# A change to a kernel

A Trainium2 kernel in Tile. Each change is traced through the code before it is run; then its result is given, and at the end why.

## The inputs

From the reference program:

~~~python
kernel_name = 'mk_gnn_ffn_d4_gnn_r8_32a928'
~~~

The reference program's inputs, by name, type and shape:

~~~text
x: float32 [256, 768]
src: int32 [4096]
dst: int32 [4096]
edge_type_3: int32 [4096]
L0_gnn_query_embs: float32 [8, 64, 768]
L0_gnn_W_rel1: float32 [3, 768, 768]
L0_gnn_W_root1: float32 [768, 768]
L0_gnn_b1: float32 [768]
L0_gnn_W_rel2: float32 [3, 768, 768]
L0_gnn_W_root2: float32 [768, 768]
L0_gnn_b2: float32 [768]
L0_gnn_Wg: float32 [768, 1536]
L0_gnn_bg: float32 [768]
L0_gnn_Wq: float32 [768, 1536]
L0_gnn_bq: float32 [768]
L0_ffn_g1: float32 [768]
L0_ffn_b1: float32 [768]
L0_ffn_g2: float32 [768]
L0_ffn_b2: float32 [768]
L0_ffn_Wr: float32 [768]
L0_ffn_br: float32 []
L0_ffn_Wq: float32 [768, 768]
L0_ffn_bq: float32 [768]
L0_ffn_Wk: float32 [768, 768]
L0_ffn_bk: float32 [768]
L0_ffn_Wv: float32 [768, 768]
L0_ffn_bv: float32 [768]
L0_ffn_Wo: float32 [768, 768]
L0_ffn_bo: float32 [768]
L0_ffn_Wm: float32 [768, 768]
L0_ffn_bm: float32 [768]
L0_ffn_W1: float32 [768, 384]
L0_ffn_bf1: float32 [384]
L0_ffn_W2: float32 [384, 768]
L0_ffn_bf2: float32 [768]
L1_gnn_W1: float32 [768, 1024]
L1_gnn_a_src1: float32 [4, 256]
L1_gnn_a_dst1: float32 [4, 256]
L1_gnn_b1: float32 [1024]
L1_gnn_g1: float32 [1024]
L1_gnn_be1: float32 [1024]
L1_gnn_Wr1: float32 [768, 1024]
L1_gnn_br1: float32 [1024]
L1_gnn_W2: float32 [1024, 768]
L1_gnn_a_src2: float32 [1, 768]
L1_gnn_a_dst2: float32 [1, 768]
L1_gnn_b2: float32 [768]
L1_gnn_g2: float32 [768]
L1_gnn_be2: float32 [768]
L1_gnn_Wr2: float32 [1024, 768]
L1_gnn_br2: float32 [768]
L1_ffn_Wr: float32 [8, 768]
L1_ffn_Wi: float32 [8, 384, 768]
L1_ffn_bi: float32 [8, 384]
L1_ffn_Wo: float32 [8, 768, 384]
L1_ffn_bo: float32 [8, 768]
L2_gnn_W1: float32 [1024, 768]
L2_gnn_att_src1: float32 [8, 128]
L2_gnn_att_dst1: float32 [8, 128]
L2_gnn_b1: float32 [1024]
L2_gnn_W2: float32 [768, 1024]
L2_gnn_att_src2: float32 [1, 768]
L2_gnn_att_dst2: float32 [1, 768]
L2_gnn_b2: float32 [768]
L2_ffn_gate_w: float32 [8, 768]
L2_ffn_gate_b: float32 [8]
L2_ffn_W1: float32 [8, 768, 768]
L2_ffn_B1: float32 [8, 768]
L2_ffn_W3: float32 [8, 768, 768]
L2_ffn_B3: float32 [8, 768]
L2_ffn_W2: float32 [8, 384, 768]
L2_ffn_B2: float32 [8, 768]
L2_ffn_Ws1: float32 [768, 768]
L2_ffn_Bs1: float32 [768]
L2_ffn_Ws3: float32 [768, 768]
L2_ffn_Bs3: float32 [768]
L2_ffn_Ws2: float32 [384, 768]
L2_ffn_Bs2: float32 [768]
L3_gnn_W: float32 [64, 64]
L3_gnn_attn_l: float32 [1, 12, 64]
L3_gnn_attn_r: float32 [1, 12, 64]
L3_gnn_W_res: float32 [64, 64]
L3_ffn_W_qkv: float32 [2304, 768]
L3_ffn_b_qkv: float32 [2304]
L3_ffn_W_gate: float32 [8, 768]
L3_ffn_b_gate: float32 [8]
L3_ffn_A: float32 [8, 16, 768]
L3_ffn_B_lora: float32 [8, 2304, 16]
L3_ffn_W_proj: float32 [768, 768]
L3_ffn_b_proj: float32 [768]
~~~

## The kernel

This version passes the check below. Parts that the changes do not touch are left out, as marked.

~~~python
from contextlib import ExitStack
import concourse.bass as bass
import concourse.tile as tile
from concourse import mybir
from concourse._compat import with_exitstack
from concourse.masks import make_identity
F32 = mybir.dt.float32
BF16 = mybir.dt.bfloat16
F16 = mybir.dt.float16
I32 = mybir.dt.int32
AF = mybir.ActivationFunctionType
OP = mybir.AluOpType
AX = mybir.AxisListType
SP = mybir.EngineType.SP
UNCHECKED = dict(skip_runtime_bounds_check_because="made on the chip within its bounds")
P = 128
N = 256
NC = 2
D = 768
KD = D // P
NE = 4096
NREL = 3
NB, LQ = 8, 64
RING, PIECE = 8, 3 * D
# ... lines 25 to 35 left out
COL_AT = {}
# ... lines 37 to 41 left out
SMALL_AT = {}
# ... lines 43 to 47 left out
def graph_ffn_stack_kernel(ctx: ExitStack, tc: tile.TileContext, a: dict, out: bass.AP):
    nc = tc.nc
    const = ctx.enter_context(tc.tile_pool(name="const", bufs=1))
    small = ctx.enter_context(tc.tile_pool(name="small", bufs=2))
    wpool = ctx.enter_context(tc.tile_pool(name="weights", bufs=RING))
# ... lines 53 to 57 left out
    def bank(name="ps"):
        turn[0] += 1
        return one_bank(("al", "sd", "al", "qy")[turn[0] % 4], name)
# ... lines 61 to 63 left out
    def acc2(name="acc"):
        return psacc.tile([P, 2, 512], F32, tag="acc", name=name)
    def st(shape, name, dtype=F32, bufs=2):
        return small.tile(shape, dtype, tag=name, name=name, bufs=bufs)
    def load_piece(pool, src, name, tag="w", bufs=None):
        kc, M = src.shape[0] // P, src.shape[1]
        t = pool.tile([P, PIECE], F32, tag=tag, name=name, bufs=bufs)[:, :kc * M].rearrange("p (c n) -> p c n", c=kc)
        nc.sync.dma_start(t, src.rearrange("(c p) n -> p c n", p=P))
        return t
# ... lines 73 to 77 left out
    pin = tc.keep_in_program_order
    def mm_t(ps, w, lo, xT, kcs, start=True, stop=True, fixed=False):
# ... lines 80 to 83 left out
    def mm_n(acc, w, xT, kcs, c, m, stop=True):
# ... lines 85 to 101 left out
        at = COL_AT[name] + i
# ... lines 103 to 106 left out
    ident = const.tile([P, P], F32, name="ident")
# ... lines 108 to 121 left out
    def norm(src, dst, d, c, g=None, b=None, spread=None):
# ... lines 123 to 129 left out
    def turn_chunk(src, dst, kcs, c, func=AF.Copy):
# ... lines 131 to 140 left out
        own = v[:, :, :, None].to_broadcast([P, NC, n, n])
# ... lines 142 to 147 left out
        mask = st([P, NC, n], name)
        nc.vector.tensor_scalar(mask, rank, float(k), None, op0=OP.is_lt)
        return mask
    def softmax8(v):
        m = st([P, NC], "sm_m")
        nc.vector.tensor_reduce(m, v, AX.X, OP.max)
        nc.vector.tensor_tensor(v, v, m[:, :, None].to_broadcast([P, NC, 8]), OP.subtract)
        nc.scalar.activation(v, v, AF.Exp)
    def normalize8(v):
        s = st([P, NC], "sm_s")
        nc.vector.tensor_reduce(s, v, AX.X, OP.add)
        nc.vector.reciprocal(s, s)
        nc.vector.tensor_tensor(v, v, s[:, :, None].to_broadcast([P, NC, 8]), OP.mult)
# ... lines 161 to 163 left out
        ps = bank("ps_router")
# ... lines 165 to 218 left out
    def gat(pool, xl, H, C, a2, cnt, neg, clamp, post, by_pair, ready=None, spread=None, fill=None):
# ... lines 220 to 222 left out
        wide = min(C, half)
        spreads, zs, rs, pts, tps, accs, due = {}, {}, {}, {}, {}, {}, []
# ... lines 225 to 268 left out
        def mix(h, d):
            if d not in accs:
                accs[d] = acc2("gat_acc")
            for lo in range(h * C, (h + w) * C, wide):
                i, at, j = lo // half, lo % half, lo // C - h
# ... lines 274 to 286 left out
        for t in range(-2, n + 3):
            now, due = due, []
# ... lines 289 to 308 left out
    def scaled(dst, acc, r, C, H, hs, d, plus):
# ... lines 310 to 313 left out
        for h in hs:
            i, at, s = h * C // half, h * C % half, slice(h * C, (h + 1) * C)
# ... lines 316 to 327 left out
    held = ctx.enter_context(tc.tile_pool(name="keep", bufs=1, space=bass.MemoryType.DRAM))
    def bias_store(pool, name, n, w):
        at, m = COL_AT[name], w * 8 * n
        ps = bank("ps_b")
        nc.tensor.transpose(ps[:m, :P], cols[:, at:at + m], ident)
        turned = pool.tile([m, P], F32, name=f"b_turned{n}")
# ... lines 334 to 337 left out
    def bias_load(pool, out, stored, n, w):
        full = pool.tile([72, w, n * P], F32, name=f"b_full{n}")
# ... lines 340 to 355 left out
    kept = held.tile([P, NC, N], F32, name="kept")
    dram = rel_ctx.enter_context(tc.tile_pool(name="dram", bufs=2, space=bass.MemoryType.DRAM))
    with tc.tile_pool(name="g0", bufs=1) as g0, tc.tile_pool(name="g0t", bufs=2) as g0t, \
            tc.tile_pool(name="g0s", bufs=3) as g0s, tc.tile_pool(name="g0w", bufs=5) as g0w:
# ... lines 360 to 364 left out
        xn = wtile("xn", (NC, D))
# ... lines 366 to 388 left out
        with tc.tile_pool(name="graph", bufs=1) as gp, tc.tile_pool(name="onehot", bufs=5) as oh:
# ... lines 390 to 401 left out
            accs = [acc2(f"cnt_acc{s}") for s in range(NC)]
            last = NE // P - 1
# ... lines 404 to 491 left out
        def node_terms(w, hT, c, i):
# ... lines 493 to 499 left out
            def place(parts):
                rows = dram.tile([P, 3, 384], BF16, tag="rows", name="hg_rows")
# ... lines 502 to 534 left out
        def blend(hT, qiT, nT, qy, c):
            cs = slice(c * P, (c + 1) * P)
            als = []
            def take():
                for i in range(2):
                    als.append(g0s.tile([P, 576], F32, tag="stg", name="al")[:, :384])
                    pin(nc.scalar.copy(als[i], al_ps[c][i]))
            first, gap = (3, 9) if c == 0 else (2, 1)
            later(1, take)
            for t in range(3):
                ks = slice(t * 2, t * 2 + 2)
                at = 256 if c == 0 or t != 1 else 0
# ... lines 547 to 561 left out
                def mix(th=th, old=old, new=new, sg=sg):
# ... lines 563 to 588 left out
        for layer in range(2):
# ... lines 590 to 593 left out
            gT = feature_tile("gT")
# ... lines 595 to 638 left out
            def total(b, f, g):
# ... lines 640 to 644 left out
            waiting, before = [], None
            for n, (b, f) in enumerate(units):
                q = qT[:, f, b * LQ:(b + 1) * LQ]
                if n % 3 == 2:
                    at = (n // 3) % 4 * LQ
# ... lines 650 to 652 left out
                if n % 3 != 2:
                    pin(nc.gpsimd.tensor_tensor(g, g, q[:, None, :].to_broadcast([P, NPB, LQ]), OP.mult))
                    waiting.append((b, f, g))
# ... lines 656 to 662 left out
                before = late[1]
# ... lines 664 to 667 left out
            hT, more = nT, []
            if layer == 0:
# ... lines 670 to 672 left out
                more = [(r, c, i) for c in range(NC) for r in range(NREL) for i in range(2)]
# ... lines 674 to 687 left out
    rows = ctx.enter_context(tc.tile_pool(name="rows", bufs=5))
    masks = ctx.enter_context(tc.tile_pool(name="masks", bufs=1))
# ... lines 690 to 692 left out
    cnt1 = masks.tile([P, NC, N], F32, name="cnt1")
    neg1 = masks.tile([P, NC, N], F32, name="neg1")
    def wide(name):
        return masks.tile([P, 2048], F32, tag="wide", name=name)
    def normed():
        return wide("xn")[:, :NC * D].rearrange("p (c d) -> p c d", c=NC)
    def row(name):
        src = a[name]
        t = rows.tile([P, 1024], F32, tag="row", name="row")[:, :src.shape[0]]
        nc.gpsimd.dma_start(t, src.partition_broadcast(P))
        return t
    with tc.tile_pool(name="f0", bufs=4) as f0, tc.tile_pool(name="f0t", bufs=5) as f0t, \
            tc.tile_pool(name="f0a", bufs=3) as f0a:
# ... lines 706 to 719 left out
        before = f0a.tile([P, NC, N], F32, name="before", bufs=1)
# ... lines 721 to 724 left out
        ps = bank("ps_score")[:, :N]
# ... lines 726 to 728 left out
        at = SMALL_AT["L0_ffn_br"]
        nc.scalar.activation(sc, ps, AF.Sigmoid, bias=smalls[:, at:at + 1])
        own = f0a.tile([P, NC], F32, name="own", bufs=1)
        mask = f0a.tile([P, NC], F32, name="mask", bufs=1)
# ... lines 733 to 744 left out
        nc.vector.tensor_scalar(keep, mask, top, None, op0=OP.is_ge)
        nc.vector.tensor_scalar(mask, mask, top, None, op0=OP.is_lt)
# ... lines 747 to 750 left out
        nc.vector.tensor_scalar(wcol, own, tot, None, op0=OP.mult)
        ps = bank("ps_pool")
# ... lines 753 to 787 left out
        bo = row("L0_ffn_bo")
# ... lines 789 to 798 left out
        accs = []
# ... lines 800 to 820 left out
        xn = normed()
# ... lines 822 to 826 left out
    def plan(tiles):
        base, room, jump, more = [0] * 8, [0] * 8, [0] * 8, []
        for u, parts in enumerate(tiles):
            at = u * P
            for r, first, n in parts:
                if first == 0:
                    base[r] = at
                assert base[r] + first == at
                room[r] += n
                at += n
        for r in range(8):
            if room[r] < min(N, 2 * N // (r + 1)):
                jump[r] = (len(tiles) + len(more)) * P - room[r] - base[r]
                more.append(r)
        return base, room, jump, more
    def ranked(pool, mask):
        def tmp(shape, name, dtype=F32):
            return pool.tile(shape, dtype, name=name)
        ps = bank("ps_pos")
        for c in range(NC):
            for q in range(c + 1):
                pin(nc.tensor.matmul(ps[:, c * 8:(c + 1) * 8], upper if q == c else ones, mask[:, q, :],
                                     start=q == 0, stop=q == c))
        for q in range(NC):
            pin(nc.tensor.matmul(ps[:, 16:24], ones, mask[:, q, :], start=q == 0, stop=q == NC - 1))
        known = tmp([P, 24], "known")
        nc.vector.tensor_copy(known, ps[:, :24])
        total = known[:, 16:24]
        gt, eq = tmp([P, 8, 8], "rank_gt"), tmp([P, 8, 8], "rank_eq")
        other = total[:, None, :].to_broadcast([P, 8, 8])
        own = total[:, :, None].to_broadcast([P, 8, 8])
        nc.vector.tensor_tensor(gt, other, own, OP.is_gt)
        nc.vector.tensor_tensor(eq, other, own, OP.is_equal)
        nc.vector.tensor_tensor(eq, eq, tri, OP.mult)
        nc.vector.tensor_tensor(gt, gt, eq, OP.add)
        rank = tmp([P, 8], "rank")
        nc.vector.tensor_reduce(rank, gt, AX.X, OP.add)
        is_r = tmp([P, 8, 8], "is_r")
        nc.vector.scalar_tensor_tensor(is_r, rank[:, None, :].to_broadcast([P, 8, 8]), float(P),
                                       by_128[:, :, None].to_broadcast([P, 8, 8]), op0=OP.mult, op1=OP.is_equal)
        nc.vector.tensor_tensor(gt, is_r, by_128[:, None, :].to_broadcast([P, 8, 8]), OP.mult)
        nc.vector.tensor_reduce(rank, gt, AX.X, OP.add)
        who = tmp([P, 8], "who", I32)
        nc.vector.tensor_scalar(who, rank, 1.0 / P, None, op0=OP.mult)
        return known[:, :16].rearrange("p (c e) -> p c e", c=NC), total, is_r, who
    def dispatch(pool, plan_t, mask, before, total, is_r):
        def tmp(shape, name, dtype=F32):
            return pool.tile(shape, dtype, name=name)
        q = tmp([P, 3, 8, 8], "of_rank")
        for i in range(3):
            nc.vector.tensor_tensor(q[:, i], is_r.rearrange("p r e -> p e r"),
# ... lines 878 to 883 stand in the diff
        nc.vector.tensor_tensor(v, v, jump, OP.mult)
        nc.vector.tensor_tensor(v, v, base, OP.add)
        nc.vector.tensor_tensor(v, v, before, OP.add)
        lo, hi = tmp([P, NC, 8], "row_lo"), tmp([P, NC, 8], "row_hi")
        nc.vector.scalar_tensor_tensor(lo, mask, -8192.0, v, op0=OP.mult, op1=OP.add)
        nc.vector.scalar_tensor_tensor(hi, mask, 8192.0, v, op0=OP.mult, op1=OP.add)
        ends = tmp([P, NC, 2], "row_ends")
        nc.vector.tensor_reduce(ends[:, :, 0], lo, AX.X, OP.min)
        nc.vector.tensor_reduce(ends[:, :, 1], hi, AX.X, OP.max)
# ... lines 893 to 919 stand in the diff
            for j in range(2):
                nc.vector.tensor_scalar(hot[:, c * 2 + j, :], count_up[:, :n * P], float(first), places[:, c, j:j + 1],
                                        op0=OP.add, op1=OP.is_equal)
        ps = bank("ps_slot")
        for u in range(n):
            for q in range(4):
                pin(nc.tensor.matmul(ps[:, u:u + 1], hot[:, q, u * P:(u + 1) * P], token[:, q // 2:q // 2 + 1],
                                     start=q == 0, stop=q == 3))
        slots = pool.tile([P, n], I32, name=name)
        nc.vector.tensor_copy(slots, ps[:, :n])
        return slots
    def down_t(acc, gT, w, c, cwT, b):
        for i in range(2):
            for k in range(3):
# ... lines 934 to 940 stand in the diff
        t = pool.tile([P, KD, P], F32, name=name)
        for k in range(0, KD, 3):
# ... lines 943 to 948 stand in the diff
        at = 0
        for r, _, n in parts:
            pin(nc.tensor.matmul(ps[at:at + n, :], xT[:, k, at:at + n], ws[r](k, lo, hi), start=start, stop=stop))
            at += n
    def down_tile(gT, ws, parts, y):
        for i in range(2):
            ps = bank("ps_y")[:, :384]
            for k in range(3):
                by_parts(ps, parts, gT, k, ws, i * 384, (i + 1) * 384, k == 0, k == 2)
# ... lines 958 to 969 stand in the diff
    sel = moe.tile([72, 8], F32, name="sel")
    b13 = moe.tile([72, 2, D], BF16, name="b13_rows")
    bi = moe.tile([72, 1, 384], BF16, name="bi_rows")
    def pick(pool, is_e, parts):
        t = pool.tile([72, P], BF16, name="own")
        at = 0
        for r, _, n in parts:
            nc.vector.tensor_copy(t[:, at:at + n], is_e[:, r:r + 1].to_broadcast([72, n]))
            at += n
        return t
    def turned(pool, g):
        gT = pool.tile([P, 3, P], F32, name="g_turned")
        ps = bank("ps_g")[:, :384].rearrange("p (k n) -> p k n", k=3)
        for k in range(3):
            pin(nc.tensor.transpose(ps[:, k, :], g[:, k * P:(k + 1) * P], ident))
        nc.scalar.copy(gT, ps)
        return gT
# ... lines 987 to 993 stand in the diff
        loaded, freed, rings, at = {}, set(), {"w": [None] * (RING - len(held_by_others)) + held_by_others}, [0]
        freed.add(None)
        def pump():
            while at[0] < len(pieces):
                key, ring, bufs, load = pieces[at[0]]
                keys = rings.setdefault(ring, [])
                if len(keys) >= bufs and keys[len(keys) - bufs] not in freed:
                    return
                loaded[key] = load()
                keys.append(key)
                at[0] += 1
        def done(*keys):
            freed.update(keys)
            pump()
        return loaded, pump, done
    TILES1 = [[(0, 0, 128)], [(0, 128, 64), (7, 0, 64)], *[[(r, 0, 128)] for r in range(1, 5)], [(5, 0, 64), (6, 0, 64)]]
    TILES2 = [[(0, 0, 128)], [(0, 128, 64), (7, 0, 64)], [(1, 0, 128)], [(3, 0, 64), (4, 0, 64)], [(2, 0, 128)],
              [(5, 0, 64), (6, 0, 64)]]
    plans = [moe.tile([P, 3, 8], F32, name=f"plan{i}") for i in range(2)]
    results = [held.tile([len(t) + len(plan(t)[3]), P, D], F32, name=f"ys{i}") for i, t in enumerate((TILES1, TILES2))]
    upper = moe.tile([P, P], F32, name="upper")
    ones = moe.tile([P, P], F32, name="ones")
    count_up = moe.tile([P, 7 * P], F16, name="count_up")
    token = moe.tile([P, NC], BF16, name="token")
    by_128 = moe.tile([P, 8], F32, name="by_128")
    def constants(pool):
# ... lines 1020 to 1026 stand in the diff
                    if r == 0 or value != values[r - 1]:
                        nc.gpsimd.memset(plans[i][:, j, r:], float(value))
        nc.vector.memset(sel, 0.0)
        for g in range(3):
            r = slice(g * 32, g * 32 + 8)
            nc.vector.tensor_copy(sel[r], ident[r, g * 32:g * 32 + 8])
        nc.vector.memset(ones, 1.0)
        up_i = pool.tile([P, 7 * P], I32, name="up_i")
        nc.gpsimd.iota(up_i, pattern=[[1, 7 * P]], base=0, channel_multiplier=0)
        nc.vector.tensor_copy(count_up, up_i)
        tok_i = pool.tile([P, NC], I32, name="tok_i")
        nc.gpsimd.iota(tok_i, pattern=[[P, NC]], base=0, channel_multiplier=1)
        nc.vector.tensor_copy(token, tok_i)
        by_i = pool.tile([P, 8], I32, name="by_i")
        nc.gpsimd.iota(by_i, pattern=[[P, 8]], base=0, channel_multiplier=0)
        nc.vector.tensor_copy(by_128, by_i)
        at_i = pool.tile([P, P], I32, name="at_i")
        nc.gpsimd.iota(at_i, pattern=[[1, P]], base=0, channel_multiplier=-1)
        nc.vector.tensor_scalar(upper, at_i, 0.0, None, op0=OP.is_gt)
    with tc.tile_pool(name="g1", bufs=1) as g1, tc.tile_pool(name="g1a", bufs=2) as g1a:
# ... lines 1047 to 1049 left out
        turn_chunk(xn, h0T, KD, 0)
        turn_chunk(xn, h0T, KD, 1)
# ... lines 1052 to 1059 left out
        for c in range(NC):
            acc = acc2("xl_acc")
            mm_n(acc, w, h0T, KD, c, hc)
            for i in range(2):
                nc.scalar.copy(xl[:, c, i * 512:(i + 1) * 512], acc[:, i, :])
# ... lines 1065 to 1079 left out
        gat(g1a, xl, 4, 256, a2, cnt1, neg1, OP.add, post, False, fill=fill,
            ready=lambda h: dots(g1a, a2, xl, 1, 4, 256, (asrc, adst), (h, h + 1)))
# ... lines 1082 to 1086 left out
        asrc, adst, b2 = row("L1_gnn_a_src2"), row("L1_gnn_a_dst2"), row("L1_gnn_b2")
# ... lines 1088 to 1099 left out
        h2 = g1.tile([P, NC, D], F32, name="h2")
# ... lines 1101 to 1113 left out
        def post(d, hs, acc, rs):
            scaled(h2, acc, rs, D, 1, hs, d, b2)
            norm(h2, h2, D, d, g_row, b_row)
            nc.vector.tensor_tensor(x[:, d, :], x[:, d, :], h2[:, d, :], OP.add)
        gat(g1a, xl2, 1, D, a2, cnt1, neg1, OP.add, post, False, fill=fill,
# ... lines 1119 to 1121 left out
        xn = normed()
        for c in range(NC):
            norm(x, xn, D, c)
    def add_acc(acc, c):
        nc.vector.tensor_tensor(halves(x[:, c, :]), acc[:, :, :384], halves(x[:, c, :]), OP.add)
    def weights_t(pool, cw, n, name):
        cwT = pool.tile([n, N], F32, name=name)
        nc.vector.memset(cwT, 1.0)
        ps = bank("ps_cw")
        for c in range(NC):
            nc.tensor.transpose(ps[:8, c * P:(c + 1) * P], cw[:, c, :], ident)
        nc.vector.tensor_copy(cwT[:8, :], ps[:8, :N])
        return cwT
    with tc.tile_pool(name="f1", bufs=1) as f1, tc.tile_pool(name="f1a", bufs=2) as f1a:
        table = held.tile([N, D], F32, name="table1")
        nc.gpsimd.dma_start(table.rearrange("(c p) d -> p c d", p=P), xn)
        xT = f1.tile([P, KD, N], F32, name="xT2")
        for c in range(NC):
            turn_chunk(xn, xT, KD, c)
        bo = f1.tile([8, D], F32, name="bo1")
        nc.gpsimd.dma_start(bo, a["L1_ffn_bo"])
        cw = router(xT, a["L1_ffn_WrT"])
        mask = rank_mask(cw, 8, 2, "mask8")
        before, total, is_r, who = ranked(f1, mask)
        def load(r, kind):
            if kind == "wi":
                index[r] = nth(who, r)
            return load_piece(wpool, a["L1_ffn_WiT" if kind == "wi" else "L1_ffn_WoT"][index[r]], kind)
# ... lines 1150 to 1162 stand in the diff
        ys = results[0]
        def take(index):
            xg = gathered("xg")
            take_rows(xg, table, index)
            return xg
        def views(parts, kind):
            return {r: (lambda k, lo, hi, t=loaded[r, kind]: t[:, k, lo:hi]) for r, _, _ in parts}
        def up(xgT, parts, own):
            ps = acc2("up_acc")[:, 0, :384]
            pin(nc.tensor.matmul(ps, own, bi[:, 0, :], start=True, stop=False))
            ws = views(parts, "wi")
            for k in range(KD):
                by_parts(ps, parts, xgT, k, ws, 0, 384, False, k == KD - 1)
            g = f1a.tile([P, 384], F32, name="g1")
            nc.scalar.activation(g, ps, AF.Gelu)
            return g
        last_use = {}
        for u, parts in enumerate(TILES1):
            for r, _, _ in parts:
# ... lines 1182 to 1212 stand in the diff
            for j, r in enumerate(more):
                parts = [(r, 0, P)]
                for kind in ("wi", "wo"):
# ... lines 1216 to 1222 stand in the diff
        xT = g2.tile([P, 8, N], F32, tag="t", name="xT3")[:, :KD, :]
        w = load_w(a["L2_gnn_W1T"], "w_g3")
        xl = g2.tile([P, NC, hc], F32, tag="l", name="xl3")
        asrc, adst, b1 = row("L2_gnn_att_src1"), row("L2_gnn_att_dst1"), row("L2_gnn_b1")
        a2 = st([P, 2, NC, 8], "gat_a8")
        for c in range(NC):
            turn_chunk(xn, xT, KD, c)
        for c in range(NC):
            acc = acc2("xl3_acc")
            mm_n(acc, w, xT, KD, c, hc)
            for i in range(2):
                nc.scalar.copy(xl[:, c, i * 512:(i + 1) * 512], acc[:, i, :])
# ... lines 1235 to 1244 left out
        asrc, adst, b2 = row("L2_gnn_att_src2"), row("L2_gnn_att_dst2"), row("L2_gnn_b2")
# ... lines 1246 to 1249 left out
        for c in range(NC):
            nc.gpsimd.tensor_tensor(x[:, c, :], x[:, c, :], b2, OP.add)
        for c in range(NC):
            acc = acc2("xl4_acc")
            mm_n(acc, w, h1T, 8, c, D)
            nc.scalar.copy(halves(xl2[:, c, :]), acc[:, :, :384])
            if c == 0:
                dots(g2a, a2, xl2, 0, 1, D, (asrc, adst), (0,))
        xn = normed()
        def post(d, hs, acc, rs):
            scaled(x, acc, rs, D, 1, hs, d, x[:, d, :])
            norm(x, xn, D, d)
        gat(g2a, xl2, 1, D, a2, cnt, neg, OP.add, post, False,
            ready=lambda h: dots(g2a, a2, xl2, 1, 1, D, (asrc, adst), (0,)))
    with tc.tile_pool(name="f2", bufs=1) as f2, tc.tile_pool(name="f2a", bufs=2) as f2a:
        table = held.tile([N, D], F32, name="table2")
        nc.gpsimd.dma_start(table.rearrange("(c p) d -> p c d", p=P), xn)
        xT = f2.tile([P, KD, N], F32, name="xT4")
        for c in range(NC):
            turn_chunk(xn, xT, KD, c)
        b2 = f2.tile([9, D], F32, name="b2")
        nc.gpsimd.dma_start(b2[0:8, :], a["L2_ffn_B2"])
        nc.gpsimd.dma_start(b2[8:9, :], a["L2_ffn_Bs2"].partition_broadcast(1))
        cw = router(xT, a["L2_ffn_gate_wT"])
        def up(o, w1, w3, xT, n, b1, b3, gT):
            p1, p3 = (bank(f"ps_e{i}")[:, :2 * n].rearrange("p (k n) -> p k n", k=2) for i in range(2))
            for ps, w in ((p1, w1), (p3, w3)):
                for j in range(2):
                    mm_t(ps[:, j, :], w, j * 384 + o * P, xT, KD, fixed=True)
            h = f2a.tile([P, 2, 384], F32, tag="h2", name="hsw")[:, :, :n]
            for j in range(2):
                nc.scalar.activation(h[:, j, :], p1[:, j, :], AF.Identity, bias=b1(j * 3 + o))
            for j in range(2):
                nc.vector.scalar_tensor_tensor(h[:, j, :], p3[:, j, :], b3(j * 3 + o), h[:, j, :],
                                               op0=OP.add, op1=OP.mult)
            nc.vector.tensor_scalar(h[:, 0, :], h[:, 0, :], 7.0, None, op0=OP.min)
            nc.vector.tensor_scalar(h[:, 1, :], h[:, 1, :], 7.0, -7.0, op0=OP.min, op1=OP.max)
            sgm = f2a.tile([P, 384], F32, tag="sgm2", name="sgm")[:, :n]
            nc.scalar.activation(sgm, h[:, 0, :], AF.Sigmoid, scale=1.702)
            nc.vector.scalar_tensor_tensor(gT[:, o, :], h[:, 1, :], 1.0, h[:, 0, :], op0=OP.add, op1=OP.mult)
            nc.vector.tensor_tensor(gT[:, o, :], gT[:, o, :], sgm, OP.mult)
        ws = [load_w(a[n], "w_s") for n in ("L2_ffn_Ws1", "L2_ffn_Ws3")]
        gs = f2.tile([P, 3, N], F32, name="gs")
        def up_shared(o):
            up(o, *ws, xT, N, lambda i: col("L2_ffn_Bs1", i), lambda i: col("L2_ffn_Bs3", i), gs)
        softmax8(cw)
        normalize8(cw)
        at = SMALL_AT["L2_ffn_gate_b"]
        s8 = st([P, NC, 8], "s8")
        nc.vector.tensor_tensor(s8, cw, smalls[:, None, at:at + 8].to_broadcast([P, NC, 8]), OP.add)
        sg = st([P, NC, 4], "sg")
        nc.vector.tensor_reduce(sg, s8.rearrange("p c (g j) -> p c g j", g=4), AX.X, OP.add)
        gm = rank_mask(sg, 4, 2, "mask4")
        gneg = st([P, NC, 4], "gneg")
        nc.vector.tensor_scalar(gneg, gm, 1.0, BIG, op0=OP.subtract, op1=OP.mult)
        s4 = s8.rearrange("p c (g j) -> p (c g) j", g=4)
        for t, op in ((gm, OP.mult), (gneg, OP.add)):
            nc.vector.tensor_tensor(s4, s4, t.rearrange("p c g -> p (c g)")[:, :, None].to_broadcast([P, NC * 4, 2]), op)
# ... lines 1308 to 1315 stand in the diff
                index[r] = nth(who, r)
            src = a[f"L2_ffn_W{kind[0]}"][index[r]]
# ... lines 1318 to 1324 stand in the diff
                for r, first, _ in parts:
                    if first == 0:
                        pieces.append(((r, kind), *(("d", DOWN) if kind == "2" else ("w", RING)),
# ... lines 1328 to 1338 stand in the diff
        ys = results[1]
        def take(index):
            xg = gathered("xg")
            take_rows(xg, table, index)
            return xg
        last_use = {}
        for u, parts in enumerate(TILES2):
            for r, _, _ in parts:
                last_use[r] = u
        def free(u, kind):
            done(*[(r, kind) for r, _, _ in TILES2[u] if last_use[r] == u])
        def views(parts, kind):
            if kind == "2":
                return {r: (lambda k, lo, hi, t=loaded[r, kind]: t[:, k, lo:hi]) for r, _, _ in parts}
            return {r: (lambda k, lo, hi, r=r: loaded[r, f"{kind}{k // 3}"][:, k % 3, lo:hi]) for r, _, _ in parts}
        def up_tile(acc, xgT, parts, n, own, ks, u=None):
            if ks[0] == 0:
                for i in range(2):
                    pin(nc.tensor.matmul(acc[:, i, :384], own, b13[:, n, i * 384:(i + 1) * 384], start=True, stop=False))
            ws = views(parts, "13"[n])
            for k in ks:
                for i in range(2):
                    by_parts(acc[:, i, :384], parts, xgT, k, ws, i * 384, (i + 1) * 384, False, k == KD - 1)
                if k % 3 == 2 and u is not None:
                    free(u, f"{'13'[n]}{k // 3}")
        def gated(acc, h):
            nc.vector.tensor_tensor(h, acc[:, :, :384], h, OP.mult)
            nc.vector.tensor_scalar(h[:, 0, :], h[:, 0, :], 7.0, None, op0=OP.min)
            sgm = f2a.tile([P, 384], F32, tag="sgm2", name="sgm2")
            nc.scalar.activation(sgm, h[:, 0, :], AF.Sigmoid, scale=1.702)
            nc.vector.tensor_scalar(h[:, 1, :], h[:, 1, :], 7.0, -7.0, op0=OP.min, op1=OP.max)
            nc.vector.scalar_tensor_tensor(h[:, 1, :], h[:, 1, :], 1.0, h[:, 0, :], op0=OP.add, op1=OP.mult)
            nc.vector.tensor_tensor(sgm, h[:, 1, :], sgm, OP.mult)
            return sgm
        def first_factor(acc):
# ... lines 1374 to 1396 stand in the diff
            if last is not None:
                finish(f2a, ys[u - 1], gT, views(TILES2[u - 1], "2"), TILES2[u - 1])
# ... lines 1399 to 1429 stand in the diff
        for i, n in enumerate(("L3_gnn_WT", "L3_gnn_WresT")):
            for j in range(2):
                nc.scalar.dma_start(bd[j * 64:(j + 1) * 64, i, j * 64:(j + 1) * 64], a[n])
        own = g3.tile([P, KD, 2, 2], F32, name="own3")
        nc.vector.memset(own, 0.0)
        for i, n in enumerate(("L3_gnn_attn_l", "L3_gnn_attn_r")):
            r = row(n)
            for j in range(2):
# ... lines 1438 to 1441 left out
                nc.vector.tensor_reduce(own[js, :, i, j], t[js], AX.X, OP.add)
        xT = g3.tile([P, KD, N], F32, name="xT5")
        for c in range(NC):
            turn_chunk(xn, xT, KD, c)
        a2 = st([P, 2, NC, 12], "gat_a12")
        ps = bank("ps_a2")
        for c in range(NC):
            for k in range(KD):
                nc.tensor.matmul(ps[:, c * 24 + k * 4:c * 24 + k * 4 + 4], xT[:, k, c * P:(c + 1) * P],
                                 own[:, k].rearrange("p w j -> p (w j)"), start=True, stop=True)
# ... lines 1452 to 1457 left out
        def piece():
            i, c = pieces.pop(0)
            acc = acc2("ft_acc")
# ... lines 1461 to 1463 left out
            pin(nc.scalar.copy(halves((ft, res)[i][:, c, :]), acc[:, :, :384]))
        def spread(h, w, ps):
            for j in range(w):
                pin(nc.tensor.matmul(ps[:, j, :], own[:, h // 2, 0, j:j + 1].to_broadcast([P, P]), xT[:, h // 2, :],
# ... lines 1468 to 1471 left out
        last_xn = normed()
# ... lines 1473 to 1478 left out
        gat(g3a, ft, 12, 64, a2, cnt, neg, OP.max, post, True, spread=spread)
        xn = last_xn
    with tc.tile_pool(name="f3", bufs=1) as f3, tc.tile_pool(name="f3a", bufs=3) as f3a:
# ... lines 1482 to 1487 left out
        cw = router(xT, a["L3_ffn_W_gateT"])
        at = SMALL_AT["L3_ffn_b_gate"]
# ... lines 1490 to 1492 left out
        mask = rank_mask(cw, 8, 2, "mask8")
# ... lines 1494 to 1496 left out
        ps = bank("ps_ad").rearrange("p (c n) -> p c n", c=4)
# ... lines 1498 to 1505 left out
        ps = bank("ps_adT")[:, :N]
# ... lines 1507 to 1601 left out
~~~

## The check

Each version is built for the chip and then run in the instruction-level simulator with its race detector on. The run must end, and the outputs must be finite and agree with the reference within bounds. A version can fail by a data race, a semaphore race, a deadlock, NaN or inf, wrong values, a read of memory that it has not written, or a refusal by the build. The simulator fills memory that was never written with NaN and refuses most reads of bytes that still belong to an earlier tile. Tile gives a tile its slot at its first write; tiles of one tag take their slots in the order in which the code first writes them, while other ready work may be reordered; a deadlock over slots is found when the kernel is built.

## Change 1, to the kernel above

~~~diff
--- before.py
+++ after.py
@@ -878,6 +878,12 @@
                                     plan_t[:, i, None, :].to_broadcast([P, 8, 8]), OP.mult)
         of = tmp([P, 3, 8], "of_expert")
         nc.vector.tensor_reduce(of, q, AX.X, OP.add)
+        full = tmp([P, 8], "over_e")
+        nc.vector.tensor_tensor(full, total, of[:, 1], OP.is_gt)
+        any_f = tmp([P, 1], "over_f")
+        nc.vector.tensor_reduce(any_f, full, AX.X, OP.max)
+        over = tmp([P, 1], "over", I32)
+        nc.vector.tensor_copy(over, any_f)
         base, room, jump = (of[:, i, None, :].to_broadcast([P, NC, 8]) for i in range(3))
         v = tmp([P, NC, 8], "row_v")
         nc.vector.tensor_tensor(v, before, room, OP.is_ge)
@@ -893,27 +899,38 @@
         places = tmp([P, NC, 2], "places")
         nc.vector.tensor_scalar(places[:, :, 0], ends[:, :, 0], 8192.0, None, op0=OP.add)
         nc.vector.tensor_scalar(places[:, :, 1], ends[:, :, 1], -8192.0, None, op0=OP.add)
-        def rest(cw):
-            rows = tmp([P, NC, 2], "rows", I32)
-            nc.vector.tensor_copy(rows, places)
+        def rest(cw, last):
             weights = tmp([P, NC, 2], "row_w")
             for i, t in enumerate((lo, hi)):
                 nc.vector.tensor_tensor(t, t, ends[:, :, i, None].to_broadcast([P, NC, 8]), OP.is_equal)
                 nc.vector.tensor_tensor(t, t, cw, OP.mult)
                 nc.vector.tensor_reduce(weights[:, :, i], t, AX.X, OP.add)
-            full = tmp([P, 8], "over_e")
-            nc.vector.tensor_tensor(full, total, of[:, 1], OP.is_gt)
-            any_f = tmp([P, 1], "over_f")
-            nc.vector.tensor_reduce(any_f, full, AX.X, OP.max)
-            over = tmp([P, 1], "over", I32)
-            nc.vector.tensor_copy(over, any_f)
-            return rows, weights, over
+            rel = tmp([P, NC, 2], "row_rel")
+            nc.vector.tensor_scalar(rel, places, float(last * P), None, op0=OP.subtract)
+            mix = neg1.rearrange("p c (j n) -> p c j n", j=2)
+            for c in range(NC):
+                for j in range(2):
+                    nc.vector.tensor_scalar(mix[:, c, j, :], count_up[:, :P], rel[:, c, j:j + 1], weights[:, c, j:j + 1],
+                                            op0=OP.is_equal, op1=OP.mult)
+            nc.vector.tensor_tensor(mix[:, :, 0, :], mix[:, :, 0, :], mix[:, :, 1, :], OP.add)
+            ps = bank("ps_mix")[:, :N]
+            for c in range(NC):
+                nc.tensor.transpose(ps[:, c * P:(c + 1) * P], mix[:, c, 0, :], ident)
+            mixT = cnt1[:, 0, :]
+            nc.scalar.copy(mixT, ps)
+            kept = tmp([P, NC, 2], "row_kept")
+            nc.vector.tensor_scalar(kept, rel, 0.0, None, op0=OP.is_lt)
+            nc.vector.scalar_tensor_tensor(kept, rel, float(P), kept, op0=OP.is_ge, op1=OP.add)
+            nc.vector.tensor_tensor(weights, weights, kept, OP.mult)
+            rows = tmp([P, NC, 2], "rows", I32)
+            nc.vector.tensor_tensor(rows, places, kept, OP.mult)
+            return rows, weights, mixT
         is_e = tmp([72, 8], "is_e", BF16)
         t = tmp([72, 8, 8], "is_e8")
         nc.vector.tensor_tensor(t, is_r[:72], sel[:, None, :].to_broadcast([72, 8, 8]), OP.mult)
         with nc.allow_low_precision("sums of one 1 and seven 0"):
             nc.vector.tensor_reduce(is_e, t, AX.X, OP.add)
-        return places, is_e, rest
+        return places, is_e, over, rest
     def find(pool, places, first, n, name):
         hot = wide("hot").bitcast(BF16).rearrange("p (q m) -> p q m", q=4)[:, :, :n * P]
         for c in range(NC):
@@ -934,7 +951,7 @@
                 pin(nc.tensor.matmul(acc[:, i, :384], gT[:, k, c * P:(c + 1) * P], w(k, i * 384, (i + 1) * 384),
                                      start=k == 0, stop=False))
             pin(nc.tensor.matmul(acc[:, i, :384], cwT[:, c * P:(c + 1) * P], b[:, i * 384:(i + 1) * 384],
-                                 start=False, stop=True))
+                                 start=False, stop=False))
     def take_rows(dst, table, index):
         nc.gpsimd.indirect_dma_start(dst, None, table, bass.IndirectOffsetOnAxis(index, 0))
     def tile_t(pool, xg, name):
@@ -943,6 +960,21 @@
             ps = bank("ps_xg")[:, :384].rearrange("p (k n) -> p k n", k=3)
             for j in range(3):
                 pin(nc.tensor.transpose(ps[:, j, :], xg[:, (k + j) * P:(k + j + 1) * P], ident))
+            nc.scalar.copy(t[:, k:k + 3, :], ps)
+        return t
+    def first_rows(pool, places, name):
+        at = pool.tile([P, NC, P], F32, name="first_at")
+        for c in range(NC):
+            nc.vector.tensor_scalar(at[:, c, :], count_up[:, :P], places[:, c, 0:1], None, op0=OP.is_equal)
+            nc.vector.scalar_tensor_tensor(at[:, c, :], count_up[:, :P], places[:, c, 1:2], at[:, c, :],
+                                           op0=OP.is_equal, op1=OP.add)
+        t = pool.tile([P, KD, P], F32, name=name)
+        for k in range(0, KD, 3):
+            ps = bank("ps_xg")[:, :384].rearrange("p (k n) -> p k n", k=3)
+            for j in range(3):
+                for c in range(NC):
+                    pin(nc.tensor.matmul(ps[:, j, :], xn[:, c, (k + j) * P:(k + j + 1) * P], at[:, c, :],
+                                         start=c == 0, stop=c == NC - 1))
             nc.scalar.copy(t[:, k:k + 3, :], ps)
         return t
     def by_parts(ps, parts, xT, k, ws, lo, hi, start, stop):
@@ -958,12 +990,18 @@
             nc.scalar.copy(y[:, i * 384:(i + 1) * 384], ps)
     def add_rows(gathered, ys, rows, weights):
         table = ys.rearrange("u p d -> (u p) d")
-        xn = normed()
         for c in range(NC):
             for j in range(2):
                 y = gathered("yg")
                 take_rows(y, table, rows[:, c, j:j + 1])
                 nc.vector.scalar_tensor_tensor(x[:, c, :], y, weights[:, c, j:j + 1], x[:, c, :], op0=OP.mult, op1=OP.add)
+    def end_tiles(accs, y, mixT):
+        xn = normed()
+        for c in range(NC):
+            for i in range(2):
+                pin(nc.tensor.matmul(accs[c][:, i, :384], mixT[:, c * P:(c + 1) * P], y[:, i * 384:(i + 1) * 384],
+                                     start=False, stop=True))
+            add_acc(accs[c], c)
             norm(x, xn, D, c)
         return xn
     moe = ctx.enter_context(tc.tile_pool(name="moe", bufs=1))
@@ -987,7 +1025,9 @@
     def finish(pool, to, gT, ws, parts):
         y = pool.tile([P, D], F32, tag="y", name="y")
         down_tile(gT, ws, parts, y)
-        nc.scalar.dma_start(to, y)
+        if to is not None:
+            nc.scalar.dma_start(to, y)
+        return y
     def nth(who, r):
         return nc.values_load(who[0:1, r:r + 1], [SP], min_val=0, max_val=7, **UNCHECKED)
     def stream(pieces, held_by_others):
@@ -1020,7 +1060,7 @@
         zero = pool.tile([P, D], F32, name="zero")
         nc.gpsimd.memset(zero, 0.0)
         for i, tiles in enumerate((TILES1, TILES2)):
-            more = results[i][len(tiles):]
+            more = results[i][len(tiles) - 1:]
             nc.gpsimd.dma_start(more.rearrange("u p d -> p u d"), zero[:, None, :].to_broadcast([P, more.shape[0], D]))
             for j, values in enumerate(plan(tiles)[:3]):
                 for r, value in enumerate(values):
@@ -1150,13 +1190,7 @@
         index = {}
         loaded, pump, done = stream([((r, kind), "w", RING, lambda r=r, kind=kind: load(r, kind)) for parts in TILES1
                                      for kind in ("wi", "wo") for r, first, _ in parts if first == 0], [])
-        pump()
-        places, is_e, rest = dispatch(f1, plans[0], mask, before, total, is_r)
-        slots = find(f1, places, 0, len(TILES1), "slots1")
-        softmax8(cw)
-        nc.vector.tensor_tensor(cw, cw, mask, OP.mult)
-        normalize8(cw)
-        cwT = weights_t(f1, cw, 8, "cwT1")
+        places, is_e, over, rest = dispatch(f1, plans[0], mask, before, total, is_r)
         more = plan(TILES1)[3]
         def gathered(name):
             return f1a.tile([P, D], F32, tag="rows", name=name, bufs=4)
@@ -1182,31 +1216,7 @@
                 last_use[r] = u
         def free(u, kind):
             done(*[(r, kind) for r, _, _ in TILES1[u] if last_use[r] == u])
-        xg = take(slots[:, 0:1])
-        rows1, w1s, over = rest(cw)
-        xgT = tile_t(f1a, xg, "xgT")
-        last = None
-        for u, parts in enumerate(TILES1):
-            now = xgT
-            if u + 1 < len(TILES1):
-                xg = take(slots[:, u + 1:u + 2])
-            g = up(now, parts, pick(f1a, is_e, parts))
-            free(u, "wi")
-            if last is not None:
-                gT = turned(f1a, last)
-            if u + 1 < len(TILES1):
-                xgT = tile_t(f1a, xg, "xgT")
-            if last is not None:
-                finish(f1a, ys[u - 1], gT, views(TILES1[u - 1], "wo"), TILES1[u - 1])
-                free(u - 1, "wo")
-            last = g
-        finish(f1a, ys[u], turned(f1a, last), views(parts, "wo"), parts)
-        for c in range(NC):
-            acc = acc2("moe_acc")
-            for i in range(2):
-                pin(nc.tensor.matmul(acc[:, i, :384], cwT[:, c * P:(c + 1) * P], bo[:, i * 384:(i + 1) * 384],
-                                     start=True, stop=True))
-            add_acc(acc, c)
+        xgT = first_rows(f1, places, "first_xgT")
         count = nc.values_load(over[0:1, 0:1], min_val=0, max_val=1, **UNCHECKED)
         with tc.If(count > 0, preferred_fallthrough_block=False):
             slots = find(f1, places, len(TILES1) * P, len(more), "slots1_more")
@@ -1216,7 +1226,40 @@
                     loaded[r, kind] = load(r, kind)
                 g = up(tile_t(f1a, take(slots[:, j:j + 1]), "xgT"), parts, pick(f1a, is_e, parts))
                 finish(f1a, ys[len(TILES1) + j], turned(f1a, g), views(parts, "wo"), parts)
-        xn = add_rows(gathered, ys, rows1, w1s)
+            index.clear()
+        pump()
+        slots = find(f1, places, P, len(TILES1) - 1, "slots1")
+        softmax8(cw)
+        nc.vector.tensor_tensor(cw, cw, mask, OP.mult)
+        normalize8(cw)
+        cwT = weights_t(f1, cw, 8, "cwT1")
+        end = len(TILES1) - 1
+        last = None
+        for u, parts in enumerate(TILES1):
+            now = xgT
+            if u < end:
+                xg = take(slots[:, u:u + 1])
+            if u == 0:
+                rows1, w1s, mixT = rest(cw, end)
+            g = up(now, parts, pick(f1a, is_e, parts))
+            free(u, "wi")
+            if last is not None:
+                gT = turned(f1a, last)
+            if u < end:
+                xgT = tile_t(f1a, xg, "xgT")
+            if last is not None:
+                finish(f1a, ys[u - 1], gT, views(TILES1[u - 1], "wo"), TILES1[u - 1])
+                free(u - 1, "wo")
+            last = g
+        add_rows(gathered, ys, rows1, w1s)
+        gT = turned(f1a, last)
+        accs = []
+        for c in range(NC):
+            accs.append(acc2("moe_acc"))
+            for i in range(2):
+                pin(nc.tensor.matmul(accs[c][:, i, :384], cwT[:, c * P:(c + 1) * P], bo[:, i * 384:(i + 1) * 384],
+                                     start=True, stop=False))
+        xn = end_tiles(accs, finish(f1a, None, gT, views(parts, "wo"), parts), mixT)
     with tc.tile_pool(name="g2", bufs=1) as g2, tc.tile_pool(name="g2a", bufs=2) as g2a:
         hc = 1024
         split = bias_load(g2, b13, stored["L2_ffn_B1"], 6, 2)
@@ -1308,8 +1351,9 @@
         mask = rank_mask(s8, 8, 2, "mask8")
         up_shared(0)
         before, total, is_r, who = ranked(f2, mask)
+        places, is_e, over, rest = dispatch(f2, plans[1], mask, before, total, is_r)
         index = {}
-        def load(r, kind):
+        def load(r, kind, ring=None):
             if r == "s":
                 return load_piece(f2a, a["L2_ffn_Ws2"], "w_down", "down", DOWN)
             if r not in index:
@@ -1318,7 +1362,10 @@
             if kind == "2":
                 return load_piece(f2a, src, "w_down", "down", DOWN)
             h = int(kind[1])
-            return load_piece(wpool, src[h * 384:(h + 1) * 384, :], "w_e")
+            src = src[h * 384:(h + 1) * 384, :]
+            if ring is not None:
+                return load_piece(f2a, src, "w_down", "down", DOWN)
+            return load_piece(wpool, src, "w_e")
         DOWN, pieces = 3, []
         for parts in TILES2:
             for kind in ("10", "11", "30", "31", "2"):
@@ -1328,11 +1375,6 @@
                                        lambda r=r, kind=kind: load(r, kind)))
         pieces.append((("s", "2"), "d", DOWN, lambda: load("s", "2")))
         loaded, pump, done = stream(pieces, ["s0", "s1", "s2", "s3"])
-        pump()
-        up_shared(1)
-        places, is_e, rest = dispatch(f2, plans[1], mask, before, total, is_r)
-        slots = find(f2, places, 0, len(TILES2), "slots2")
-        nc.vector.tensor_tensor(cw, cw, mask, OP.mult)
         more = plan(TILES2)[3]
         def gathered(name):
             return f2a.tile([P, D], F32, tag="rows", name=name, bufs=4)
@@ -1374,23 +1416,46 @@
             h = f2a.tile([P, 2, 384], F32, tag="h2", name="h2")
             nc.scalar.copy(h, acc[:, :, :384])
             return h
+        up_shared(1)
+        count = nc.values_load(over[0:1, 0:1], min_val=0, max_val=1, **UNCHECKED)
+        with tc.If(count > 0, preferred_fallthrough_block=False):
+            slots = find(f2, places, len(TILES2) * P, len(more), "slots2_more")
+            for j, r in enumerate(more):
+                parts = [(r, 0, P)]
+                index[r] = nth(who, r)
+                own = pick(f2a, is_e, parts)
+                xgT = tile_t(f2a, take(slots[:, j:j + 1]), "xgT")
+                for n in range(2):
+                    acc = acc2("more_acc")
+                    for h in range(2):
+                        loaded[r, f"{'13'[n]}{h}"] = load(r, f"{'13'[n]}{h}", f2a)
+                        up_tile(acc, xgT, parts, n, own, range(h * 3, h * 3 + 3))
+                    if n == 0:
+                        h2 = first_factor(acc)
+                loaded[r, "2"] = load(r, "2")
+                finish(f2a, ys[len(TILES2) + j], turned(f2a, gated(acc, h2)), views(parts, "2"), parts)
+            index.clear()
+        pump()
+        slots = find(f2, places, 0, len(TILES2), "slots2")
         xg = take(slots[:, 0:1])
+        nc.vector.tensor_tensor(cw, cw, mask, OP.mult)
         up_shared(2)
         done("s0", "s1", "s2", "s3")
-        rows2, w2s, over = rest(cw)
+        end = len(TILES2) - 1
+        rows2, w2s, mixT = rest(cw, end)
         cwT = weights_t(f2, cw, 9, "cwT2")
         xgT = tile_t(f2a, xg, "xgT")
         last = None
         for u, parts in enumerate(TILES2):
             own, now = pick(f2a, is_e, parts), xgT
-            if u + 1 < len(TILES2):
+            if u < end:
                 xg = take(slots[:, u + 1:u + 2])
             acc = acc2("up1_acc")
             up_tile(acc, now, parts, 0, own, range(6), u)
             h = first_factor(acc)
             if last is not None:
                 gT = turned(f2a, last)
-            if u + 1 < len(TILES2):
+            if u < end:
                 xgT = tile_t(f2a, xg, "xgT")
             acc = acc2("up3_acc")
             up_tile(acc, now, parts, 1, own, range(3), u)
@@ -1399,31 +1464,15 @@
                 free(u - 1, "2")
             up_tile(acc, now, parts, 1, own, range(3, 6), u)
             last = gated(acc, h)
+        add_rows(gathered, ys, rows2, w2s)
         ws2 = views([("s", 0, P)], "2")["s"]
-        acc = acc2("moe2_acc0")
-        down_t(acc, gs, ws2, 0, cwT, b2)
-        add_acc(acc, 0)
-        finish(f2a, ys[u], turned(f2a, last), views(parts, "2"), parts)
-        acc = acc2("moe2_acc1")
-        down_t(acc, gs, ws2, 1, cwT, b2)
-        add_acc(acc, 1)
-        count = nc.values_load(over[0:1, 0:1], min_val=0, max_val=1, **UNCHECKED)
-        with tc.If(count > 0, preferred_fallthrough_block=False):
-            slots = find(f2, places, len(TILES2) * P, len(more), "slots2_more")
-            for j, r in enumerate(more):
-                parts = [(r, 0, P)]
-                index[r] = nth(who, r)
-                for kind in ("10", "11", "30", "31", "2"):
-                    loaded[r, kind] = load(r, kind)
-                own = pick(f2a, is_e, parts)
-                xgT = tile_t(f2a, take(slots[:, j:j + 1]), "xgT")
-                acc = acc2("up1_acc")
-                up_tile(acc, xgT, parts, 0, own, range(6))
-                h = first_factor(acc)
-                acc = acc2("up3_acc")
-                up_tile(acc, xgT, parts, 1, own, range(6))
-                finish(f2a, ys[len(TILES2) + j], turned(f2a, gated(acc, h)), views(parts, "2"), parts)
-        xn = add_rows(gathered, ys, rows2, w2s)
+        accs = []
+        for c in range(NC):
+            accs.append(acc2("moe2_acc"))
+            down_t(accs[c], gs, ws2, c, cwT, b2)
+            if c == 0:
+                gT = turned(f2a, last)
+        xn = end_tiles(accs, finish(f2a, None, gT, views(parts, "2"), parts), mixT)
     with tc.tile_pool(name="g3", bufs=1) as g3, tc.tile_pool(name="g3a", bufs=2) as g3a:
         bd = g3.tile([P, 2, P], F32, name="bd")
         nc.vector.memset(bd, 0.0)
~~~

### Trace

1. The hunks, in order.
 - `dispatch`: `over_e`, `over_f` and `over` move ahead of `row_v`.
 - `rest(cw, last)`: adds `row_rel`, `row_kept`, a mix matrix in `neg1`, a `ps_mix` bank and `mixT` in `cnt1[:, 0, :]`. `rows` becomes `places * kept`.
 - `down_t`: its last matmul gets `stop=False`.
 - `first_rows` is new: `first_at` (1 KiB) and `first_xgT` (3 KiB) in `f1`, reading `xn`.
 - `add_rows` loses the norm. `end_tiles` is new and closes the PSUM groups.
 - `finish` may skip its DMA and returns `y`. The zero fill starts one tile earlier.
 - L1 block: the If moves before `pump()`, `find` starts at `P`, and the last tile stays on the chip.
 - L2 block: the If moves likewise and its up weights use tag `down`. Both accumulators stay open to the end.

2. Mix indices in L1. `TILES1` has 7 tiles, so `end = 6` and `rel = places - 768`. A row in the last tile has rel 0..127, an earlier row is negative, and an overflow row starts at 896, so rel is 128 or more. `kept` is `(rel < 0) + (rel >= 128)`, exactly 0 or 1. Each pair is therefore handled once: by a gather with its weight, or by the mix matrix, since `count_up[:, :P]` equals `rel` only for 0..127. A pair not kept has row 0 and weight 0, and row 0 holds finite data from tile 0.

3. Mix indices in L2. `TILES2` has 6 tiles, so `end = 5` and the base is 640. Its last tile is `(5, 6)`, the same `parts` left after the loop. Overflow begins at 768, rel 128. This also holds.

4. Orientation. `mix[:, c, 0, :]` is [token, slot]. Transposed into `ps[:, c*P:(c+1)*P]` it gives [slot, token], and `mixT` is [128, 256]. As the stationary operand against `y` [slot, 384], the product is [token, 384], which matches `accs[c][:, i, :384]`. All operands are F32. `ps_mix` uses 1 KiB of a bank. Two pointer scalars in one `tensor_scalar`, `rel` and `weights`, are both F32, which satisfies the Trainium skill's page on DVE scalar operands.

5. Are `neg1` and `cnt1` still needed? The printed users are the two L1 `gat` calls, both traced before `f1`. The printed L2 and L3 `gat` calls take `cnt, neg`. The first L2 call lies in lines left out. Within a layer, `cnt1[:, 0, :]` is written once and read by `end_tiles`. L2's rewrite is ordered behind L1's reads by tile tracking.

6. The stale `xn` question. Tag `wide` sits in `masks`, bufs=1, and both `hot` and `xn` use it. Does `first_rows` read `xn` after `hot` takes the slot? In L1, `xgT = first_rows(...)` stands before the If and before both `find` calls, so the readers come first. `first_rows` uses the enclosing `xn`, set by `xn = normed()` just before `add_acc` is defined; `end_tiles` assigns only its own local. In L2 nothing reads `xn` after `turn_chunk` and the table DMA. If the If is skipped, the later `find` outside it still needs its own wait for `xn`. That is the same class as the old code, where a second `hot` inside the If preceded `normed()` outside, though this alone proves nothing about the builder. Tile's role is to generate every semaphore, and no printed line bypasses it.

7. `first_rows` arithmetic. The stationary operand is `xn[:, c, 128 features]` and the moving one is `at[:, c, :]` [token, slot], so the result is [feature, slot], the layout of `tile_t`. Groups run c=0 start, c=1 stop, for each j in turn. The next j's start clears bits across the bank, but the previous group is finished and data is not cleared. An empty slot gives zero, where token 0 stood before; no pair points there.

8. Slots in L1. `find(f1, places, P, 6)` compares `count_up + 128` for 128..895. u=0 takes column 0, which is tile 1; u=3 takes column 3, tile 4; u=5 takes column 5, tile 6; u=6 takes none. The width is 768 of the 1024 available.

9. The If in L1 before `pump()`. `plan` gives rooms 192,128,128,128,128,64,64,64 against limits 256,256,170,128,102,85,73,64, so `more = [0,1,2,5,6]`. Ten `w` loads run through a ring of 8. Each pair is consumed in its own iteration, so at most two are needed at once, and earlier GNN weights have no later reader. Afterwards `index.clear()` empties `index`, and each `wi` load sets `index[r]` anew with `nth`. `loaded` holds leftovers for those keys, but `pump` overwrites each key before its use. Its schedule equals the old one, in which a missing key would have raised an error.

10. The If in L2. `ws` holds four `w` slots until `up_shared(2)`, so up pieces in tag `w` would matter there. The up pieces go through `load(..., f2a)` to tag `down`, bufs 3, each loaded and used in turn. `more` has 7 entries, 7*128 = 896 ≤ 1024 columns of `hot`, and `count_up` is exactly 896 wide. `index[r]` is set first, so `load` does not call `nth` twice. `up_tile` is passed `u=None`, so nothing is freed in the stream. `loaded[r, "10"]` exists before k=0..2 read it, and `"11"` before k=3..5.

11. Accumulators held together. `accs[0]` and `accs[1]` need two slots of tag `acc`. The bufs value is in lines left out, but `accs = [acc2(f"cnt_acc{s}") for s in range(NC)]` in the graph stage already makes two. Between opening and closing, only `turned` and `down_tile` use PSUM, through `bank`. In L2 `accs[1]` waits for `gated`, traced earlier. No cycle appears.

12. Flags. Each `accs[c][:, i]` is its own bank: L1 opens with `start=True, stop=False` and L2 with `start=k == 0`. `end_tiles` uses `start=False, stop=True`. No other `start` touches those banks, so the bits survive and the sum is complete.

13. DRAM rows. `ys[6]` in L1 and `ys[5]` in L2 are never written by `finish` now. `results[i][len(tiles) - 1:]` zeroes them, so the whole-table view has no unwritten part. `add_rows` follows the loop, after `ys[u - 1]` for the last u was sent, and after the If's rows.

14. Order of values. In L1 `rest(cw, end)` at u=0 follows `normalize8(cw)`. In L2 it follows the mask product. `over` is read from `of[:, 1]`, which is complete above it. x gets gathered rows first and `add_acc` then norms, so xn includes all terms.

15. Space: about 4 KiB more in `f1`, bytes in `f2`. The total cannot be formed from printed lines.

16. Weighing. No certain fault stands. The riskiest new access is `first_rows` reading `xn` in the one-slot `wide` tag, closed by its place before any `find`. Residual doubt lies in `f1` space, the left-out use of `cnt1`, and slot handover through an If now placed early. The forecast is a pass.

Verdict before the run: it passes the check (chance of passing: 77 in 100).

### Result

The version passed the check. It also gave the right result on a Trainium2 chip.

## Why change 1 passed

A near version deadlocked:

~~~text
DeadlockException: Deadlock detected!
Tile row_5611 (needed by I-5612, InstDMACopy from kernel.py::702) is waiting for a slot of tag 'row' (without tag= or offset=, a tile's tag is its name) of pool 'rows' (bufs=5); all of that tag's slots are held by row_5253, row_5255, row_5257, row_5607, row_5609.
Tile hot_4415 (needed by I-4414, BassTileConditionalBlock from kernel.py::1220) is waiting for a slot of tag 'wide' of pool 'masks' (bufs=1); all of that tag's slots are held by xn_4275.
If the tiles on a line above must be live at the same time, raise bufs= for their tag or give some of them another tag.
  line 1647, in kernel: with tile.TileContext(nc) as tc:
~~~

From that version to this one:

~~~diff
--- before.py
+++ after.py
@@ -1061,5 +1061,5 @@
         nc.gpsimd.memset(zero, 0.0)
         for i, tiles in enumerate((TILES1, TILES2)):
-            more = results[i][len(tiles):]
+            more = results[i][len(tiles) - 1:]
             nc.gpsimd.dma_start(more.rearrange("u p d -> p u d"), zero[:, None, :].to_broadcast([P, more.shape[0], D]))
             for j, values in enumerate(plan(tiles)[:3]):
@@ -1217,4 +1217,5 @@
         def free(u, kind):
             done(*[(r, kind) for r, _, _ in TILES1[u] if last_use[r] == u])
+        xgT = first_rows(f1, places, "first_xgT")
         count = nc.values_load(over[0:1, 0:1], min_val=0, max_val=1, **UNCHECKED)
         with tc.If(count > 0, preferred_fallthrough_block=False):
@@ -1228,5 +1229,4 @@
             index.clear()
         pump()
-        xgT = first_rows(f1a, places, "xgT")
         slots = find(f1, places, P, len(TILES1) - 1, "slots1")
         softmax8(cw)
~~~

The place most easily broken is tag `wide` in pool `masks`, bufs=1, shared by `xn` (`normed()`) and `hot` (`find`). `first_rows` reads `xn` directly, so it must come before anything that needs the slot for `hot`. Here `xgT = first_rows(f1, places, "first_xgT")` stands before `tc.If(count > 0, ...)`.

In the near version `xgT = first_rows(f1a, places, "xgT")` stood after the If and after `pump()`. The `find` inside the If needs the slot for `hot`, so the whole conditional block waits for it. The message says so: hot_4415, needed by BassTileConditionalBlock, waits for tag 'wide', held by xn_4275. The slot could be freed only after the later `first_rows` had read `xn`, and those reads stand behind the block. The message does not name them; they are the likely pair, since they are the moved readers of `xn`.

The line about row_5611 is likely a consequence, as that tile comes later in the stream. The deciding rule is in the message and the code: one slot, and a last reader that must precede its next owner. It was found while building, so nothing reached a chip. The present version gave the right result on a chip.

The trace in hindsight. The forecast was right. Step 6 decided it: `first_rows(...)` "stands before the If and before both `find` calls", so every direct reader of `xn` precedes the first `hot`. Step 16 named the same access as the riskiest. The recounts agree: `more` is [0,1,2,5,6] in L1 and has 7 entries in L2; 7*128 = 896 fits the 1024 columns of `hot` and equals the width of `count_up`; the bases are 768 and 640.

The pass settles the doubts left open: the space in `f1`, the reuse of `cnt1` and `neg1`, the number of `acc` slots, and the handover of `wide` through the early If. It does not by itself show that the overflow branch ran.

To carry over. When a conditional block that allocates from a one-slot tag is moved earlier, or a new direct reader of that tag's current tile is added, check that every reader of the old tile is written before the block; a reader after it that must stay behind the block deadlocks the build.
